# A change to a kernel

A Trainium2 kernel in raw Bass. Each change is traced through the code before it is run; then its result is given, and at the end why.

## The kernel

This version passes the check below. Parts that the changes do not touch are left out, as marked.

~~~python
from contextlib import ExitStack
import concourse.bass as bass
from concourse import mybir
F32 = mybir.dt.float32
BF16 = mybir.dt.bfloat16
I32 = mybir.dt.int32
I16 = mybir.dt.int16
ALU = mybir.AluOpType
ACT = mybir.ActivationFunctionType
AX_X = mybir.AxisListType.X
P = 128
HEADS = 8
PARTS = 3
WIN = P // PARTS
ROWS_W = WIN * PARTS
TILES = 4
ROWS = P * TILES
RING = 4
EPS = 1e-5
Z_EPS = 1e-6
CLIP = 5.0
ROUND = 1.5 * 2.0 ** 23
def graph_attention_then_sage_kernel(nc, x, src, dst, edge_attr_t, Wq, bq, Wk, bk, We, be, Wv, bv,
                                     Wl, bl, Wr, gamma, beta, out):
    N, D = x.shape
    E = src.shape[0]
    DH = D // HEADS
    KV = 2 * D
    KVQ = 3 * D
    MSG = D + HEADS
    NB = -(-(-(-E // ROWS)) // RING) * RING
    RINGS = NB // RING
    G = -(-N // ROWS)
    NT = G * TILES
    NPAD = G * ROWS
    FULL = N // P
    REST = N - FULL * P
    USED = -(-N // P)
    LASTB = NB - RING
    STRIDE = (RINGS - 2) // (G - 1)
    BPG = STRIDE * RING
    LATE = RING - 1
    QCH = NB // 4
    WHOLE = E // ROWS
    assert G % 2 == 1 and NB % 4 == 0 and QCH <= P and WHOLE > 3 * QCH and N + WIN <= NPAD and N < 2 ** 15
    assert RINGS - 2 == STRIDE * (G - 1)
    def start_of(b):
        return min(b * ROWS, E - ROWS) if isinstance(b, int) else b * ROWS
    def only_repeats(b):
        return isinstance(b, int) and repeated_partitions(b) == P
    def gathers(k, w, j):
        return w * sum(not only_repeats(b) for b in range(k, NB, RING)) + (j + 1)
    def repeated_partitions(b):
        return min(max(b * ROWS - (E - ROWS), 0), ROWS) // TILES
    kv_tab = nc.dram_tensor("kv_tab", [NPAD, KV], F32, kind="Internal").ap()
    q_tab = nc.dram_tensor("q_tab", [NPAD * PARTS, D], BF16, kind="Internal").ap()
    rel_tab = nc.dram_tensor("rel_tab", [NB, ROWS], I16, kind="Internal").ap()
    h1_tab = nc.dram_tensor("h1_tab", [NPAD, D], F32, kind="Internal").ap()
    def node_rows(table, g):
        return table[bass.ds(g * ROWS, ROWS), :].rearrange("(t p) f -> p t f", p=P)
    def edges(vec, b):
        return vec[bass.ds(start_of(b), ROWS)]
    with ExitStack() as ctx:
        def sb(name, shape, dt=F32):
            return ctx.enter_context(nc.sbuf_tensor(name, shape, dt))
        def sem(name):
            return ctx.enter_context(nc.semaphore(name))
# ... lines 68 to 91 left out
        def setup_only(columns):
            taken[0] += columns
            return h_flat[:, taken[0] - columns:taken[0]]
        rel_f = setup_only(4 * ROWS).rearrange("q (c e) -> q c e", c=4)
        dst_nat = setup_only(4 * ROWS).bitcast(I32).rearrange("q (c e) -> q c e", c=4)
        rel_nat = setup_only(2 * ROWS).bitcast(I16).rearrange("q (c e) -> q c e", c=4)
        diag_mn, diag_mx = setup_only(NB), setup_only(NB)
        base_r, span_r = setup_only(NB)[0:1, :], setup_only(NB)[0:1, :]
# ... lines 100 to 111 left out
        idx = sb("idx", [P, RING, TILES], I32)
        dst_row = sb("dst_row", [ROWS_W, RING, ROWS], I16)
        q_win = sb("q_win", [ROWS_W, RING, D], BF16)
        ea_t = sb("ea_t", [D + 1, RING, ROWS])
        sel = sb("sel", [P, 2, TILES, WIN])
        sel_t = sb("sel_t", [ROWS_W, 2, TILES, P], BF16)
# ... lines 118 to 125 left out
        normed = sb("normed", [P, 2, TILES, D])
        h_t = sb("h_t", [D + 1, 2, ROWS])
        kvq_out = sb("kvq_out", [P, 2, TILES, KVQ])
        q_out = sb("q_out", [P, 2, TILES, PARTS, D], BF16)
        q_rest = sb("q_rest", [P, 2, TILES, D])
        h_out = q_rest
        rz = sb("rz", [P, 2, TILES * HEADS])
        acc_stage = kvq_out[:, 0, :, :].rearrange("p t f -> p (t f)")[:, 0:ROWS]
        node_squares = kvq_out[:, 1, :, :].rearrange("p t f -> p (t f)")[:, 0:TILES * D].rearrange("p (t f) -> p t f", f=D)
        first_mean, mean_b, scale_b, shift_b, mean_sq = (sb(name, [P, D]) for name in (
            "first_mean", "mean_b", "scale_b", "shift_b", "mean_sq"))
        psum = ctx.enter_context(nc.psum_tensor("psum", [P, 8, 512], F32))
# ... lines 138 to 180 left out
        s_qrest = sem("s_qrest")
        s_qmid = sem("s_qmid")
        s_qlow = sem("s_qlow")
        s_kvst = [sem(f"s_kvst{k}") for k in range(2)]
        s_qst = [sem(f"s_qst{k}") for k in range(2)]
        s_e = sem("s_e")
        s_q = sem("s_q")
# ... lines 188 to 214 left out
        s_acc1 = sem("s_acc1")
        s_pass1 = sem("s_pass1")
        s_zero_ps = sem("s_zero_ps")
        s_own_ld = sem("s_own_ld")
        s_own_ps = sem("s_own_ps")
        s_own_t = sem("s_own_t")
        s_fst = sem("s_fst")
        s_own_lin = sem("s_own_lin")
        s_lin = sem("s_lin")
        s_deg_step = sem("s_deg_step")
        s_neigh = sem("s_neigh")
        s_hh = sem("s_hh")
        s_first = sem("s_first")
        s_first_step = sem("s_first_step")
        s_hc = sem("s_hc")
        s_fsq = sem("s_fsq")
        s_stat = sem("s_stat")
        s_bn_step = sem("s_bn_step")
        s_var = sem("s_var")
        s_bstd = sem("s_bstd")
        s_shift = sem("s_shift")
        s_scaled = sem("s_scaled")
        s_shifted = sem("s_shifted")
        s_o = sem("s_o")
        s_out = sem("s_out")
        CONSTS = 13
        PADDED, IOTAS, IDENTITY, ONE, ONE_ROWS, CLEARED = 1, 4, 6, 9, 13, 14
        X_FIRST, X_LOADS = 3, 4
        def passes(eng):
            eng.wait_ge(s_base, 1)
            return eng.value_load(passes_i[0:1, 0:1], min_val=1, max_val=N // WIN + 1)
        def base_of(eng, b, w):
            first = eng.value_load(base_i[0:1, bass.ds(b, 1)], min_val=0, max_val=N - 1)
            node = first + w * WIN
            return (node + (node > N) * (N - node)).with_bounds(min_val=0, max_val=N)
        def orderly(eng):
            eng.wait_ge(s_base, 1)
            return eng.value_load(orderly_i[0:1, 0:1], min_val=0, max_val=1)
        def edge_steps(eng, w, step, in_order=None, midway=(), behind=()):
            def one(b, k, j):
                step(b, k, w * NB + b, w * RINGS + j,
                     isinstance(b, int) and b == 0, isinstance(b, int) and b == NB - 1, j)
            def rings(g, i0, i1):
                with eng.Fori(i0, i1) as i:
                    j = i + (g * STRIDE + 1)
                    for k in range(RING):
                        one(j * RING + k, k, j)
            def between(stages, g):
                due = [(late, fn) for late, fn in stages if not (isinstance(g, int) and g < late)]
                if due:
                    with eng.If(in_order == 1):
                        for late, fn in due:
                            fn(g - late)
            def group_rings(g):
                if any(not (isinstance(g, int) and g < late) for late, fn in midway):
                    rings(g, 0, STRIDE // 2)
                    between(midway, g)
                    rings(g, STRIDE // 2, STRIDE)
                else:
                    rings(g, 0, STRIDE)
                between(behind, g)
            latest = max([late for late, fn in list(midway) + list(behind)], default=0)
            for k in range(RING):
                one(k, k, 0)
            for g in range(latest):
                group_rings(g)
            with eng.Fori(latest, G - 1) as g:
                group_rings(g)
            between(midway, G - 1)
            for k in range(RING):
                one(LASTB + k, k, RINGS - 1)
        def other_groups(eng, in_order, stages):
            with eng.If(in_order == 0):
                with eng.Fori(0, G - 1) as g:
                    for left, fn in stages:
                        fn(g)
                for left, fn in stages:
                    if left < 0:
                        fn(G - 1)
            most = max(left for left, fn in stages)
            if most > 0:
                for left, fn in stages:
                    if left == 0:
                        fn(G - 1)
                with eng.If(in_order == 1):
                    for g in range(G - 1 - most, G - 1):
                        for left, fn in stages:
                            if g + left >= G - 1:
                                fn(g)
            for left, fn in stages:
                if left > 0 or left == most == 0:
                    fn(G - 1)
        def added(g, turns):
            return turns * NB + 2 if turns is not None else g * BPG + (BPG + LATE + 2)
        def node_stages(eng, *stages):
            depth = max(behind for behind, fn in stages)
            start = max(2, depth + depth % 2)
            rounds = (G - start) // 2
            def apart(s):
                for behind, fn in stages:
                    if 0 <= s - behind < G:
                        fn(s - behind, (s - behind) % 2, (s - behind) // 2)
            for s in range(start):
                apart(s)
            with eng.Fori(0, rounds) as r:
                for s in (start, start + 1):
                    for behind, fn in stages:
                        fn(r * 2 + (s - behind), (s - behind) % 2, r + (s - behind) // 2)
            for s in range(start + 2 * rounds, G + depth):
                apart(s)
        def stores(k):
            return 16 * ((G + 1 - k) // 2 + 1)
        def used_rows(g, t):
            return min(max(N - g * ROWS - t * P, 0), P)
        def is_last(g):
            return isinstance(g, int) and g == G - 1
        def group(g):
            return bass.ds(g * TILES, TILES)
        block = ctx.enter_context(nc.Block())
        @block.sync
        def _(sp):
            for s, count in ((s_e, 2), (s_q, 2), (s_kq, RING), (s_kqe, 2), (s_msg, RING),
                             (s_agg, 2), (s_acc, 2), (s_agg1, RING), (s_acc1, 2), (s_sel1, 2),
                             (s_ht_ps, 2), (s_ht, 2), (s_kvq, 2), (s_kvq_out, 2), (s_qhigh, 2), (s_qrest, 2), (s_qlow, 2),
                             (s_kvst[0], 16), (s_kvst[1], 16), (s_qst[0], 16), (s_qst[1], 16),
                             (s_mt, 1), (s_hout, 1), (s_h1, 1), (s_h1st, 16),
                             (s_own_ps, 1), (s_own_t, 1), (s_own_lin, 1), (s_lin, 1), (s_hh, 1), (s_stat, 1)):
                sp.sem_inc(s, count)
            sp.dma_start(dst_nat[0:QCH, 0:3, :],
                         dst[0:3 * QCH * ROWS].rearrange("(c q e) -> q c e", c=3, e=ROWS)).then_inc(s_dst_nat, 16)
            sp.dma_start(dst_nat[0:WHOLE - 3 * QCH, 3, :],
                         dst[3 * QCH * ROWS:WHOLE * ROWS].rearrange("(q e) -> q e", e=ROWS)).then_inc(s_dst_nat, 16)
            for b in range(WHOLE, NB):
                sp.dma_start(dst_nat[b - 3 * QCH:b - 3 * QCH + 1, 3, :],
                             edges(dst, b).rearrange("(a e) -> a e", a=1)).then_inc(s_dst_nat, 16)
            tile_rows = lambda t0, t1: x[t0 * P:t1 * P, :].rearrange("(t p) f -> p t f", p=P)
            sp.dma_start(x_sb[:, 0:X_FIRST * TILES, :], tile_rows(0, X_FIRST * TILES)).then_inc(s_x_first, 16)
            row = lambda v: v.rearrange("(a d) -> a d", a=1)
            for to, of in ((wkvq[0:D, KV:KVQ], Wq), (wkvq[D:D + 1, KV:KVQ], row(bq)),
                           (wkvq[0:D, 0:D], Wk), (wkvq[0:D, D:KV], Wv), (wkvq[D:D + 1, 0:D], row(bk)),
                           (wkvq[D:D + 1, D:KV], row(bv)), (wl_in[:, :], Wl), (wr_in[:, :], Wr),
                           (we[0:D, :], We), (we[D:D + 1, :], row(be)),
                           (wr[D:D + 1, :], row(bl)), (gamma_b[:, :], row(gamma).to_broadcast([P, D])),
                           (beta_b[:, :], row(beta).to_broadcast([P, D]))):
                sp.dma_start(to, of).then_inc(s_const, 16)
            chunk = -(-(FULL - X_FIRST * TILES) // X_LOADS)
            for t0 in range(X_FIRST * TILES, FULL, chunk):
                t1 = min(t0 + chunk, FULL)
                sp.dma_start(x_sb[:, t0:t1, :], tile_rows(t0, t1)).then_inc(s_x, 16)
            sp.wait_ge(s_pool, PADDED)
            sp.dma_start(x_sb[0:REST, FULL, :], x[FULL * P:N, :]).then_inc(s_x, 16)
            sp.wait_ge(s_rel, 1)
            sp.dma_start(rel_tab.rearrange("(c q) e -> q c e", c=4), rel_nat[0:QCH, :, :]).then_inc(s_relst, 16)
            def store_kv(g, k, j):
                sp.wait_ge(s_kvq_out, g + 3)
                sp.dma_start(node_rows(kv_tab, g), kvq_out[:, k, :, 0:KV]).then_inc(s_kvst[k], 16)
            def store_q(g, k, j):
                sp.wait_ge(s_qlow, g + 3)
                sp.dma_start(q_tab[bass.ds(g * ROWS * PARTS, ROWS * PARTS), :]
                             .rearrange("(t p s) f -> p t (s f)", p=P, s=PARTS),
                             q_out[:, k, :, :, :].rearrange("p t s f -> p t (s f)")).then_inc(s_qst[k], 16)
            node_stages(sp, (0, store_kv), (1, store_q))
            with sp.Fori(0, passes(sp)) as w:
                def load(b, k, n, turn, first, last, j):
                    sp.wait_ge(s_kq, n + 1)
                    if not only_repeats(b):
                        sp.dma_start(idx[:, k, :], edges(src, b).rearrange("(p t) -> p t", t=TILES)).then_inc(s_idx[k], 16)
                    sp.wait_ge(s_msg, n + 1)
                    sp.dma_start(ea_t[0:D, k, :], edge_attr_t[:, bass.ds(start_of(b), ROWS)]).then_inc(s_ea[k], 16)
                    if first:
                        sp.wait_ge(s_relst, 16)
                        for i in range(2):
                            sp.wait_ge(s_qst[i], stores(i))
                    sp.dma_start(dst_row[:, k, :], rel_tab[bass.ds(b, 1), :]
                                 .to_broadcast([ROWS_W, ROWS])).then_inc(s_dstrow[k], 16)
                    sp.dma_start(q_win[:, k, :],
                                 q_tab[bass.ds(base_of(sp, b, w) * PARTS, ROWS_W), :]).then_inc(s_qwin[k], 16)
                edge_steps(sp, w, load)
            turns, in_order = passes(sp), orderly(sp)
            sp.wait_ge(s_msg, turns * NB + RING)
            sp.sem_inc(s_gate, 1)
            with sp.Fori(0, turns) as w:
                def load1(b, k, n, turn, first, last, j):
                    if only_repeats(b):
                        return
                    sp.wait_ge(s_agg1, n + 1)
                    sp.dma_start(idx[:, k, :], edges(src, b).rearrange("(p t) -> p t", t=TILES)).then_inc(s_idx1[k], 16)
                def load_own(g):
                    sp.wait_ge(s_h1st, 16 * (G + 1))
                    sp.wait_ge(s_own_ps, g + 1)
                    sp.sem_inc(s_gate, 1)
                    sp.dma_start(normed[:, 0, :, :], node_rows(h1_tab, g)).then_inc(s_own_ld, 16)
                edge_steps(sp, w, load1, in_order, midway=[(0, load_own)])
            other_groups(sp, in_order, [(-1, load_own)])
            def store_out(g, k, j):
                sp.wait_ge(s_o, g + 1)
                if is_last(g):
                    for t in range(TILES):
                        rows = used_rows(g, t)
                        if rows:
                            at = g * ROWS + t * P
                            sp.dma_start(out[at:at + rows, :], h_sb[0:rows, g * TILES + t, :]).then_inc(s_out, 16)
                else:
                    sp.dma_start(node_rows(out, g), h_sb[:, group(g), :]).then_inc(s_out, 16)
            node_stages(sp, (0, store_out))
            sp.wait_ge(s_out, 16 * (G - 1 + USED - (G - 1) * TILES))
        @block.gpsimd
        def _(pool):
            def made(ins, count=[0]):
                ins.then_inc(s_pool, 1)
                count[0] += 1
                pool.wait_ge(s_pool, count[0])
            made(pool.memset(x_sb[:, FULL:NT, :], 0.0))
            made(pool.iota(iota_i[:, :], pattern=[[1, WIN]], base=0, channel_multiplier=0))
            made(pool.iota(due_i, pattern=[[ROWS, G], [0, BPG]], base=0, channel_multiplier=0))
            made(pool.iota(iota_pi[:, :], pattern=[[0, 1]], base=0, channel_multiplier=1))
            made(pool.memset(ident[:, :], 0.0))
            made(pool.affine_select(out=ident[:, :], in_=ident[:, :], compare_op=ALU.not_equal, fill=1.0, base=0,
                                    pattern=[[-1, P]], channel_multiplier=1))
            made(pool.memset(ones[:, :], 1.0))
            made(pool.memset(eps[:, :], EPS))
            made(pool.memset(zero[:, :], 0.0))
            made(pool.memset(wl[:, :], 0.0))
            made(pool.memset(wl[D:D + 1, D:D + 1], 1.0))
            made(pool.memset(h_t[D:D + 1, :, :], 1.0))
            made(pool.memset(ea_t[D:D + 1, :, :], 1.0))
            made(pool.memset(acc[:, :], 0.0))
            def third_part(g, k, j):
                pool.wait_ge(s_qmid, g + 1)
                pool.sem_inc(s_gate, 1)
                pool.tensor_tensor(q_out[:, k, :, 2, :], q_rest[:, k, :, :], q_out[:, k, :, 1, :],
                                   ALU.subtract).then_inc(s_qlow, 1)
            node_stages(pool, (0, third_part))
            for k in range(2):
                pool.wait_ge(s_kvst[k], stores(k))
            with pool.Fori(0, passes(pool)) as w:
                def gather(b, k, n, turn, first, last, j):
                    if only_repeats(b):
                        return
                    pool.wait_ge(s_idx[k], gathers(k, w, j) * 16)
                    pool.sem_inc(s_gate, 1)
                    pool.wait_ge(s_msg, n + 1)
                    pool.sem_inc(s_gate, 1)
                    for t in range(TILES):
                        pool.indirect_dma_start(
                            out=kv_slot[k][:, t, :], out_offset=None, in_=kv_tab[:, :],
                            in_offset=bass.IndirectOffsetOnAxis(ap=idx[:, k, t:t + 1], axis=0)).then_inc(s_kv[k], 16)
                edge_steps(pool, w, gather)
            pool.wait_ge(s_acc0, 1)
            for k in range(RING):
                pool.memset(h1_slot[k][:, :, D:D + 1], 1.0).then_inc(s_ones_col, 1)
                pool.wait_ge(s_ones_col, k + 1)
            pool.wait_ge(s_h1st, 16 * (G + 1))
            with pool.Fori(0, passes(pool)) as w:
                def gather1(b, k, n, turn, first, last, j):
                    if only_repeats(b):
                        return
                    pool.wait_ge(s_idx1[k], gathers(k, w, j) * 16)
                    pool.sem_inc(s_gate, 1)
                    for t in range(TILES):
                        pool.indirect_dma_start(
                            out=h1_slot[k][:, t, 0:D], out_offset=None, in_=h1_tab[:, :],
                            in_offset=bass.IndirectOffsetOnAxis(ap=idx[:, k, t:t + 1], axis=0)).then_inc(s_h1g[k], 16)
                edge_steps(pool, w, gather1)
            pool.wait_ge(s_shift, 1)
            def shift(g, k, j):
                rows = h_sb[:, group(g), :]
                pool.wait_ge(s_scaled, g + 1)
                pool.sem_inc(s_gate, 1)
                pool.tensor_tensor(rows, rows, shift_b[:, :].unsqueeze(1).to_broadcast([P, TILES, D]),
                                   ALU.add).then_inc(s_shifted, 1)
            node_stages(pool, (0, shift))
        @block.tensor
        def _(pe):
# ... lines 489 to 504 left out
            def turn_normed(g, k, j):
                pe.wait_ge(s_normed, g + 1)
                pe.wait_ge(s_kvq_out, g + 1)
                for t in range(TILES):
                    mm = pe.transpose(node_banks[k][0:D, t, KVQ:KVQ + P], normed[:, k, t, :], ident[:, :])
                mm.then_inc(s_ht_ps, 1)
            def project(k, tiles):
                for t in tiles:
                    mm = pe.matmul(node_banks[k][:, t, 0:KVQ], h_t[:, k, t * P:(t + 1) * P], wkvq[:, :],
                                   start=True, stop=True)
                return mm
            def project_most(g, k, j):
                pe.wait_ge(s_ht, g + 3)
                project(k, range(TILES - 1))
            def project_last(g, k, j):
                project(k, [TILES - 1]).then_inc(s_kvq, 1)
# ... lines 521 to 523 left out
            pe.wait_ge(s_rel_out, 4)
            node_stages(pe, (3, project_most), (2, turn_normed), (3, project_last))
            pe.wait_ge(s_kvq_out, G + 2)
            turns, in_order = passes(pe), orderly(pe)
            def turn_sums(g):
                pe.wait_ge(s_mst, g + 1)
                pe.wait_ge(s_hout, g + 1)
                for t in range(TILES):
                    mm = pe.transpose(b_node[:, t * MSG:(t + 1) * MSG], acc_stage[0:MSG, t * P:(t + 1) * P],
                                      ident[0:MSG, 0:MSG])
                mm.then_inc(s_mt, 1)
            with pe.Fori(0, turns) as w:
                def aggregate(k, n):
                    pe.wait_ge(s_msg, n + 1 + RING)
                    pe.wait_ge(s_acc, n + 1)
                    for t in range(TILES):
                        mm = pe.matmul(b_agg[k % 2][0:MSG, 0:WIN], msg[:, k % 2, t, :], sel[:, k % 2, t, :],
                                       start=(t == 0), stop=(t == TILES - 1))
                    mm.then_inc(s_agg, 1)
                def step(b, k, n, turn, first, last, j):
                    edge = ea_t[:, k, :].rearrange("c (p t) -> c t p", t=TILES)
                    pe.wait_ge(s_ea[k], (turn + 1) * 16)
# ... lines 546 to 557 left out
                    if not first:
                        aggregate((k - 1) % RING, n - 1)
                    if last:
                        aggregate(k, n)
                edge_steps(pe, w, step, in_order, midway=[(1, turn_sums)])
            other_groups(pe, in_order, [(0, turn_sums)])
            def own_product(g):
                pe.wait_ge(s_own_ld, g * 16 + 16)
                pe.wait_ge(s_own_t, g + 1)
                for t in range(TILES):
                    mm = pe.transpose(b_own_t[0:D, t * P:(t + 1) * P], normed[:, 0, t, :], ident[:, :])
                mm.then_inc(s_own_ps, 1)
                pe.wait_ge(s_own_t, g + 2)
                pe.wait_ge(s_hh, g + 1)
                for t in range(TILES):
                    mm = pe.matmul(b_own[:, t * D:(t + 1) * D], h_t[:, 0, t * P:(t + 1) * P], wr[:, :],
                                   start=True, stop=True)
                mm.then_inc(s_own_lin, 1)
            def neighbour_product(g):
                pe.wait_ge(s_fst, g + 1)
                pe.wait_ge(s_hh, g + 1)
                for t in range(TILES):
                    mm = pe.matmul(b_neigh[:, t * (D + 1):(t + 1) * (D + 1)], acc_stage[0:D + 1, t * P:(t + 1) * P], wl[:, :],
                                   start=True, stop=True)
                mm.then_inc(s_lin, 1)
                if not is_last(g):
                    with pe.If(g == 0):
                        pe.wait_ge(s_hh, 2)
                        pe.matmul(b_first[:, 0:TILES * D], ones[:, :], h_sb[:, group(0), :], start=True,
                                  stop=True).then_inc(s_first, 1)
            def sum_group(g):
                pe.wait_ge(s_hc, g + 1)
                pe.wait_ge(s_fsq, g + 1)
                if is_last(g):
                    for t in range(TILES):
                        rows = used_rows(g, t)
# ... lines 594 to 607 left out
            with pe.Fori(0, turns) as w:
                def step1(b, k, n, turn, first, last, j):
                    if not only_repeats(b):
                        pe.wait_ge(s_h1g[k], gathers(k, w, j) * (16 * TILES))
                    pe.wait_ge(s_sel1, n + 3)
                    pe.wait_ge(s_acc1, n + 1)
                    for t in range(TILES):
                        mm = pe.matmul(b_agg[k % 2][0:D + 1, 0:WIN], h1_slot[k][:, t, :], sel[:, k % 2, t, :],
                                       start=(t == 0), stop=(t == TILES - 1))
                    mm.then_inc(s_agg1, 1)
# ... lines 618 to 620 left out
        def _(act):
            def deviation(k):
                return nc.scalar.activation(node_sq[:, k, :], node_sq[:, k, :], ACT.Sqrt, bias=eps[:, 0:1], scale=1.0 / D)
            act.wait_ge(s_const, 16 * CONSTS)
            nc.scalar.mul(wkvq[:, KV:KVQ], wkvq[:, KV:KVQ], float(DH) ** -0.5).then_inc(s_wq, 1)
            act.wait_ge(s_rel_t, 1)
            for c in range(4):
                nc.scalar.copy(dst_rel0[:, c * QCH:(c + 1) * QCH, :].rearrange("p q t -> p t q"),
                               bank[4 + c][:, 0:TILES * QCH].rearrange("p (t q) -> p t q", t=TILES)).then_inc(s_rel_out, 1)
            act.wait_ge(s_pool, ONE)
            def root(g, k, j):
                act.wait_ge(s_sqsum, g + 1)
                deviation(k).then_inc(s_std, 1)
            def rows_out(g, k, j):
                act.wait_ge(s_kvq, g + 3)
                act.wait_ge(s_kvst[k], (j + 1) * 16)
                act.wait_ge(s_qrest, g + 1)
                nc.scalar.copy(kvq_out[:, k, :, :], node_banks[k][:, :, 0:KVQ]).then_inc(s_kvq_out, 1)
            def square(g, k, j):
                act.wait_ge(s_cent, g + 1)
                nc.scalar.activation(squares[:, k, :, :], centred[:, k, :, :], ACT.Square).then_inc(s_sq, 1)
            def cut_off(g, k, j):
                act.wait_ge(s_ht_ps, g + 3)
                act.wait_ge(s_kvq, g + 1)
                nc.scalar.activation(h_t[0:D, k, :].rearrange("f (t p) -> f t p", p=P),
                                     node_banks[k][0:D, :, KVQ:KVQ + P], ACT.Relu).then_inc(s_ht, 1)
            def second_part(g, k, j):
                act.wait_ge(s_qrest, g + 3)
                nc.scalar.copy(q_out[:, k, :, 1, :], q_rest[:, k, :, :]).then_inc(s_qmid, 1)
            node_stages(act, (2, cut_off), (1, root), (3, rows_out), (0, square), (4, second_part))
            turns, in_order = passes(act), orderly(act)
            def stage_sums(g, turns=None):
                columns = acc[:, bass.ds(g * ROWS, ROWS)]
                act.wait_ge(s_acc, added(g, turns))
                act.wait_ge(s_mt, g + 1)
                act.sem_inc(s_gate, 1)
                nc.scalar.copy(acc_stage[0:MSG, :], columns).then_inc(s_mst, 1)
                act.wait_ge(s_mst, g + 1)
                act.sem_inc(s_gate, 1)
                nc.scalar.copy(columns, zero[0:MSG, :].to_broadcast([MSG, ROWS])).then_inc(s_clear, 1)
            def normalise(g):
                act.wait_ge(s_msq_step, g * 2 + 2)
                deviation(0).then_inc(s_mstd, 1)
                act.wait_ge(s_mrstd, g + 1)
                act.wait_ge(s_h1st, g * 16 + 16)
                for t in range(TILES):
                    made = nc.scalar.activation(normed[:, 0, t, :], centred[:, 0, t, :], ACT.Relu, scale=node_r[:, 0, t:t + 1])
                made.then_inc(s_h1, 1)
                act.wait_ge(s_h1, g + 2)
                nc.scalar.dma_start(node_rows(h1_tab, g), normed[:, 0, :, :]).then_inc(s_h1st, 16)
            with act.Fori(0, turns) as w:
                def step(b, k, n, turn, first, last, j):
                    act.wait_ge(s_clip, n + 1)
                    act.wait_ge(s_agg, n + 1)
                    nc.scalar.activation(msg[:, k % 2, :, D:MSG], score[:, :].rearrange("p (t h) -> p t h", h=HEADS),
                                         ACT.Exp).then_inc(s_exp, 1)
                edge_steps(act, w, step, in_order, midway=[(2, normalise)], behind=[(0, stage_sums)])
            other_groups(act, in_order, [(0, lambda g: stage_sums(g, turns)), (1, normalise)])
            def own_transposed(g):
                act.wait_ge(s_own_ps, g + 2)
                act.wait_ge(s_own_lin, g + 1)
                nc.scalar.copy(h_t[0:D, 0, :], b_own_t[0:D, :]).then_inc(s_own_t, 1)
            def stage_and_square(g, turns=None):
                act.wait_ge(s_acc1, added(g, turns))
                act.wait_ge(s_lin, g + 1)
                act.sem_inc(s_gate, 1)
                nc.scalar.copy(acc_stage[0:D + 1, :], acc[0:D + 1, bass.ds(g * ROWS, ROWS)]).then_inc(s_fst, 1)
                act.wait_ge(s_hc, g + 1)
                act.wait_ge(s_stat, g + 1)
                act.sem_inc(s_gate, 1)
                nc.scalar.activation(node_squares, h_sb[:, group(g), :], ACT.Square).then_inc(s_fsq, 1)
            with act.Fori(0, turns) as w:
                edge_steps(act, w, lambda b, k, n, turn, first, last, j: None, in_order,
                           midway=[(0, own_transposed)], behind=[(0, stage_and_square)])
            other_groups(act, in_order, [(-1, own_transposed), (0, lambda g: stage_and_square(g, turns))])
# ... lines 696 to 698 left out
        def _(dve):
            def per_node(v):
                return v.unsqueeze(2).to_broadcast([P, TILES, D])
            def per_feature(v):
                return v.unsqueeze(1).to_broadcast([P, TILES, D])
            def counted(s_step, before):
                count = [0]
                def step(ins):
                    count[0] += 1
                    ins.then_inc(s_step, 1)
                    dve.wait_ge(s_step, before + count[0])
                return step
            def spread(rows, k, own_step, done):
                own_step(nc.vector.reduce_sum(node_sum[:, k, :], rows, AX_X))
                dve.sem_inc(s_gate, 1)
                nc.vector.scalar_tensor_tensor(out=centred[:, k, :, :], in0=per_node(node_sum[:, k, :]), scalar=-1.0 / D,
                                               in1=rows, op0=ALU.mult, op1=ALU.add).then_inc(done, 1)
            step = counted(s_win_step, 0)
            dve.wait_ge(s_dst_nat, 16 * (2 + NB - WHOLE))
            step(nc.vector.tensor_reduce(col_mn[0:QCH, :], dst_nat[0:QCH, :, :], AX_X, ALU.min))
            step(nc.vector.tensor_reduce(col_mx[0:QCH, :], dst_nat[0:QCH, :, :], AX_X, ALU.max))
            dve.wait_ge(s_pool, IDENTITY)
            for c in range(4):
# ... lines 722 to 724 left out
            for c in range(4):
                nc.vector.tensor_scalar(rel_f[0:QCH, c, :], dst_nat[0:QCH, c, :], col_mn[0:QCH, c:c + 1],
                                        None, ALU.subtract).then_inc(s_rel_f, 1)
            dve.wait_ge(s_rel_f, 4)
            nc.vector.tensor_copy(rel_nat[0:QCH, :, :], rel_f[0:QCH, :, :]).then_inc(s_rel, 1)
            step(nc.vector.tensor_copy(iota_p, iota_pi))
            step(nc.vector.tensor_scalar(third, iota_p, (PARTS - 1) / 2.0, 1.0 / PARTS, ALU.subtract, ALU.mult))
            step(nc.vector.tensor_scalar(third, third, ROUND, None, ALU.add))
            step(nc.vector.tensor_scalar(row_node[:, :], third, ROUND, -float(WIN), ALU.subtract, ALU.add))
            nc.vector.tensor_copy(iota_w[:, :], iota_i[:, :])
            dve.wait_ge(s_bc, 1)
            step(nc.vector.tensor_copy(base_r, bank[2][0:1, 0:NB]))
            step(nc.vector.tensor_tensor(span_r, bank[3][0:1, 0:NB], base_r, ALU.subtract))
            step(nc.vector.tensor_reduce(span_m, span_r, AX_X, ALU.max))
            step(nc.vector.tensor_scalar(span_m, span_m, (WIN - 1) / 2.0, 1.0 / WIN, ALU.subtract, ALU.mult))
            step(nc.vector.tensor_scalar(span_m, span_m, ROUND, None, ALU.add))
            step(nc.vector.tensor_scalar(span_m, span_m, ROUND, 1.0, ALU.subtract, ALU.add))
            step(nc.vector.tensor_copy(passes_i[0:1, :], span_m))
            step(nc.vector.tensor_tensor(early[:, LATE:NB], due_i[:, 0:NB - LATE], base_r[:, LATE:NB], ALU.is_gt))
            step(nc.vector.tensor_reduce(early_m, early[:, LATE:NB], AX_X, ALU.max))
            step(nc.vector.tensor_tensor(early_m, early_m, span_m, ALU.add))
            nc.vector.tensor_scalar(orderly_i[0:1, :], early_m, 1.0, None, ALU.is_equal)
# ... lines 747 to 750 left out
            nc.vector.tensor_copy(wr[0:D, :], bank[0][0:D, P:P + D]).then_inc(s_wt_sb, 1)
            def sum_squares(g, k, j):
                dve.wait_ge(s_sq, g + 1)
                nc.vector.reduce_sum(node_sq[:, k, :], squares[:, k, :, :], AX_X).then_inc(s_sqsum, 1)
            def sum_features(g, k, j):
                if isinstance(g, int) and g == 0:
                    dve.wait_ge(s_x_first, 16)
                if isinstance(g, int) and g == X_FIRST:
                    dve.wait_ge(s_x, 16 * (X_LOADS + 1))
                nc.vector.reduce_sum(node_sum[:, k, :], x_sb[:, group(g), :], AX_X).then_inc(s_sum_step, 1)
            def centre(g, k, j):
                dve.wait_ge(s_sum_step, g + 1)
                dve.sem_inc(s_gate, 1)
                nc.vector.scalar_tensor_tensor(out=centred[:, k, :, :], in0=per_node(node_sum[:, k, :]), scalar=-1.0 / D,
                                               in1=x_sb[:, group(g), :], op0=ALU.mult, op1=ALU.add).then_inc(s_cent, 1)
            def factors_of(g, k, j):
                dve.wait_ge(s_std, g + 1)
                nc.vector.reciprocal(node_r[:, k, :], node_sq[:, k, :]).then_inc(s_rstd_step, 1)
            def scale(g, k, j):
                dve.wait_ge(s_rstd_step, g + 1)
                dve.wait_ge(s_ht_ps, g + 1)
                nc.vector.tensor_tensor(normed[:, k, :, :], centred[:, k, :, :], per_node(node_r[:, k, :]),
                                        ALU.mult).then_inc(s_normed, 1)
            def first_of_q(g, k, j):
                dve.wait_ge(s_kvq_out, g + 3)
                dve.wait_ge(s_qst[k], (j + 1) * 16)
                dve.sem_inc(s_gate, 1)
                nc.vector.tensor_copy(q_out[:, k, :, 0, :], kvq_out[:, k, :, KV:KVQ]).then_inc(s_qhigh, 1)
            def rest_of_q(g, k, j):
                dve.wait_ge(s_qhigh, g + 3)
                dve.wait_ge(s_qlow, g + 1)
                nc.vector.tensor_tensor(q_rest[:, k, :, :], kvq_out[:, k, :, KV:KVQ], q_out[:, k, :, 0, :],
                                        ALU.subtract).then_inc(s_qrest, 1)
            node_stages(dve, (2, scale), (0, sum_features), (1, sum_squares), (0, centre), (4, first_of_q), (1, factors_of), (4, rest_of_q))
            dve.wait_ge(s_rel_out, 4)
            step = counted(s_place_step, 0)
            for b in range(WHOLE, NB):
                rep = repeated_partitions(b)
                if rep:
                    step(nc.vector.memset(dst_rel0[0:rep, b, :], -1.0 - WIN))
            def place_windows():
                return nc.vector.tensor_scalar(dst_rel[:, :, :], dst_rel0[:, :, :], float(WIN), None, ALU.add)
            step(place_windows())
            def move_windows(done, w, turned):
                nc.vector.tensor_scalar(dst_rel[:, :, :], dst_rel[:, :, :], float(WIN), None,
                                        ALU.subtract).then_inc(done, 1)
                if turned:
                    nc.vector.tensor_scalar(row_node[:, :], row_node[:, :], float(WIN), None, ALU.add).then_inc(done, 1)
                dve.wait_ge(done, (w + 1) * (2 if turned else 1))
            def select(b, k):
                return nc.vector.tensor_tensor(
                    sel[:, k % 2, :, :], iota_w[:, :].unsqueeze(1).to_broadcast([P, TILES, WIN]),
                    dst_rel[:, bass.ds(b, 1), :].rearrange("p a t -> p (a t)").unsqueeze(2).to_broadcast([P, TILES, WIN]),
                    ALU.is_equal)
            def add_sums(b, k, w, n, rows, s_from, credit, s_done):
                at = acc[0:rows, bass.ds(base_of(dve, b, w), WIN)]
                dve.wait_ge(s_from, n + 1 + credit)
                dve.wait_ge(s_done, n + 2)
                dve.sem_inc(s_gate, 1)
                nc.vector.tensor_tensor(at, at, b_agg[k % 2][0:rows, 0:WIN], ALU.add).then_inc(s_done, 1)
            dve.wait_ge(s_pool, CLEARED)
            turns, in_order = passes(dve), orderly(dve)
# ... lines 813 to 826 left out
            def centre1(g):
                rows = x_sb[:, group(g), :]
                dve.wait_ge(s_res, g + 1)
                dve.wait_ge(s_h1, g + 1)
                dve.sem_inc(s_gate, 1)
                spread(rows, 0, counted(s_msum_step, g), s_mcent)
                dve.wait_ge(s_mcent, g + 1)
                own_step = counted(s_msq_step, g * 2)
                own_step(nc.vector.tensor_tensor(node_squares, centred[:, 0, :, :], centred[:, 0, :, :], ALU.mult))
                nc.vector.reduce_sum(node_sq[:, 0, :], node_squares, AX_X).then_inc(s_msq_step, 1)
            def factors(g):
                dve.wait_ge(s_mstd, g + 1)
                nc.vector.reciprocal(node_r[:, 0, :], node_sq[:, 0, :]).then_inc(s_mrstd, 1)
            with dve.Fori(0, turns) as w:
                move_windows(s_pass, w, True)
                def select_t(b, k, n, turn):
                    dve.wait_ge(s_dstrow[k], (turn + 1) * 16)
                    dve.wait_ge(s_q, n + 1)
                    nc.vector.tensor_scalar(sel_t[:, k % 2, :, :], dst_row[:, k, :].rearrange("w (p t) -> w t p", t=TILES),
                                            row_node[0:ROWS_W, 0:1], None, ALU.is_equal).then_inc(s_sel_t, 1)
                def step(b, k, n, turn, first, last, j):
                    if first:
                        select_t(b, k, n, turn)
# ... lines 850 to 854 left out
                    nc.vector.tensor_tensor(p3, kv_slot[k][:, :, 0:D], b_q[k % 2][:, 0:TILES * D]
                                            .rearrange("p (t f) -> p t f", f=D), ALU.mult).then_inc(s_kq, 1)
                    if not last:
                        select_t(b + 1, (k + 1) % RING, n + 1, turn + (k + 1) // RING)
                    dve.wait_ge(s_e, n + 3)
# ... lines 860 to 868 left out
                    dve.wait_ge(s_dot, n + 1)
                    nc.vector.tensor_scalar(score[:, :], score[:, :], -CLIP, CLIP, ALU.max, ALU.min).then_inc(s_clip, 1)
                    dve.wait_ge(s_exp, n + 1)
                    nc.vector.tensor_tensor(heads(msg[:, k % 2, :, 0:D]), heads(kv_slot[k][:, :, D:KV]),
                                            msg[:, k % 2, :, D:MSG].unsqueeze(3).to_broadcast([P, TILES, HEADS, DH]),
                                            ALU.mult).then_inc(s_msg, 1)
                    if last:
                        add_sums(b, k, w, n, MSG, s_agg, 2, s_acc)
                edge_steps(dve, w, step, in_order, midway=[(1, add_means), (2, factors)], behind=[(1, centre1)])
# ... lines 878 to 880 left out
            def second_layer(g):
# ... lines 882 to 884 left out
                dve.wait_ge(s_lin, g + 2)
                own_step(nc.vector.tensor_scalar(node_sum[:, 0, :].unsqueeze(2), products[:, :, D:D + 1], 1.0, None, ALU.max))
                own_step(nc.vector.reciprocal(node_r[:, 0, :], node_sum[:, 0, :]))
                nc.vector.tensor_tensor(centred[:, 0, :, :], products[:, :, 0:D], per_node(node_r[:, 0, :]),
# ... lines 889 to 891 left out
                nc.vector.tensor_tensor(rows, b_own[:, 0:TILES * D].rearrange("p (t f) -> p t f", f=D), centred[:, 0, :, :],
                                        ALU.add).then_inc(s_hh, 1)
                if not is_last(g):
                    with dve.If(g == 0):
                        first_step = counted(s_first_step, 0)
                        dve.wait_ge(s_first, 1)
                        first_step(nc.vector.reduce_sum(first_mean[:, :], over_tiles(b_first), AX_X))
                        first_step(nc.vector.tensor_scalar(first_mean[:, :], first_mean[:, :], 1.0 / ROWS, None, ALU.mult))
                dve.wait_ge(s_hh, g + 2)
                dve.sem_inc(s_gate, 1)
                nc.vector.tensor_tensor(rows, rows, per_feature(first_mean[:, :]), ALU.subtract).then_inc(s_hc, 1)
            def over_tiles(sums):
                return sums[:, 0:TILES * D].rearrange("p (t f) -> p f t", f=D)
            nc.vector.memset(b_sum[:, 0:TILES * D], 0.0)
            nc.vector.memset(b_sum_sq[:, 0:TILES * D], 0.0).then_inc(s_zero_ps, 1)
            dve.wait_ge(s_clear, G)
            with dve.Fori(0, turns) as w:
                move_windows(s_pass1, w, False)
                def step1(b, k, n, turn, first, last, j):
                    dve.wait_ge(s_agg1, n + 3)
                    dve.sem_inc(s_gate, 1)
                    select(b, k).then_inc(s_sel1, 1)
                    if not first:
                        add_sums(b - 1, (k - 1) % RING, w, n - 1, D + 1, s_agg1, RING, s_acc1)
                    if last:
                        add_sums(b, k, w, n, D + 1, s_agg1, RING, s_acc1)
                edge_steps(dve, w, step1, in_order, behind=[(0, second_layer)])
# ... lines 919 to 925 left out
            nc.vector.scalar_tensor_tensor(out=scale_b[:, :], in0=scale_b[:, :], scalar=1.0 / N, in1=mean_sq[:, :],
                                           op0=ALU.mult, op1=ALU.subtract).then_inc(s_var, 1)
            dve.wait_ge(s_const, 16 * CONSTS)
            dve.wait_ge(s_bstd, 1)
            step(nc.vector.reciprocal(scale_b[:, :], scale_b[:, :]))
            step(nc.vector.tensor_tensor(scale_b[:, :], scale_b[:, :], gamma_b[:, :], ALU.mult))
            step(nc.vector.tensor_tensor(mean_b[:, :], mean_b[:, :], scale_b[:, :], ALU.mult))
            nc.vector.tensor_tensor(shift_b[:, :], beta_b[:, :], mean_b[:, :], ALU.subtract).then_inc(s_shift, 1)
            def scale_h(g, k, j):
                rows = h_sb[:, group(g), :]
                nc.vector.tensor_tensor(rows, rows, per_feature(scale_b[:, :]), ALU.mult).then_inc(s_scaled, 1)
            def finish(g, k, j):
                rows = h_sb[:, group(g), :]
                dve.wait_ge(s_shifted, g + 1)
                dve.sem_inc(s_gate, 1)
                nc.vector.scalar_tensor_tensor(out=rows, in0=rows, scalar=0.0, in1=x_sb[:, group(g), :],
                                               op0=ALU.max, op1=ALU.add).then_inc(s_o, 1)
            node_stages(dve, (0, scale_h), (2, finish))
_INS = ['x', 'src', 'dst', 'edge_attr_96', 'L0_gnn_Wq', 'L0_gnn_bq', 'L0_gnn_Wk', 'L0_gnn_bk', 'L0_gnn_We', 'L0_gnn_be',
        'L0_gnn_Wv', 'L0_gnn_bv', 'L1_gnn_Wl', 'L1_gnn_bl', 'L1_gnn_Wr', 'L1_gnn_gamma', 'L1_gnn_beta']
def kernel(**inputs):
# ... lines 947 to 952 left out
    for name in _INS:
# ... lines 954 to 956 left out
        args.append(nc.dram_tensor(f"in_{name}_dram", a.shape, _mybir.dt.from_np(a.dtype), kind="ExternalInput").ap())
    out = nc.dram_tensor("out_0_dram", arrays["in_x_dram"].shape, _mybir.dt.float32, kind="ExternalOutput").ap()
    graph_attention_then_sage_kernel(nc, *args, out)
    r = _run(nc, [arrays], core_ids=[0])
    return r.results[0]["out_0_dram"]
~~~

## The check

Each version is built for the chip and then run in the instruction-level simulator with its race detector on. The run must end, and the outputs must be finite and agree with the reference within bounds. A version can fail by a data race, a semaphore race, a deadlock, NaN or inf, wrong values, a read of memory that it has not written, or a refusal by the build. The simulator fills memory that was never written with NaN and refuses most reads of bytes that still belong to an earlier tile.

## Change 1, to the kernel above

~~~diff
--- before.py
+++ after.py
@@ -239,7 +239,7 @@
         s_out = sem("s_out")
         CONSTS = 13
         PADDED, IOTAS, IDENTITY, ONE, ONE_ROWS, CLEARED = 1, 4, 6, 9, 13, 14
-        X_FIRST, X_LOADS = 3, 4
+        X_FIRST, X_LOADS = 8, 4
         def passes(eng):
             eng.wait_ge(s_base, 1)
             return eng.value_load(passes_i[0:1, 0:1], min_val=1, max_val=N // WIN + 1)
@@ -368,12 +368,7 @@
             def store_kv(g, k, j):
                 sp.wait_ge(s_kvq_out, g + 3)
                 sp.dma_start(node_rows(kv_tab, g), kvq_out[:, k, :, 0:KV]).then_inc(s_kvst[k], 16)
-            def store_q(g, k, j):
-                sp.wait_ge(s_qlow, g + 3)
-                sp.dma_start(q_tab[bass.ds(g * ROWS * PARTS, ROWS * PARTS), :]
-                             .rearrange("(t p s) f -> p t (s f)", p=P, s=PARTS),
-                             q_out[:, k, :, :, :].rearrange("p t s f -> p t (s f)")).then_inc(s_qst[k], 16)
-            node_stages(sp, (0, store_kv), (1, store_q))
+            node_stages(sp, (0, store_kv))
             with sp.Fori(0, passes(sp)) as w:
                 def load(b, k, n, turn, first, last, j):
                     sp.wait_ge(s_kq, n + 1)
@@ -440,6 +435,8 @@
             made(pool.memset(ea_t[D:D + 1, :, :], 1.0))
             made(pool.memset(acc[:, :], 0.0))
             def third_part(g, k, j):
+                if is_last(g):
+                    return
                 pool.wait_ge(s_qmid, g + 1)
                 pool.sem_inc(s_gate, 1)
                 pool.tensor_tensor(q_out[:, k, :, 2, :], q_rest[:, k, :, :], q_out[:, k, :, 1, :],
@@ -647,7 +644,12 @@
             def second_part(g, k, j):
                 act.wait_ge(s_qrest, g + 3)
                 nc.scalar.copy(q_out[:, k, :, 1, :], q_rest[:, k, :, :]).then_inc(s_qmid, 1)
-            node_stages(act, (2, cut_off), (1, root), (3, rows_out), (0, square), (4, second_part))
+            def store_q(g, k, j):
+                act.wait_ge(s_qlow, g + 3)
+                nc.scalar.dma_start(q_tab[bass.ds(g * ROWS * PARTS, ROWS * PARTS), :]
+                                    .rearrange("(t p s) f -> p t (s f)", p=P, s=PARTS),
+                                    q_out[:, k, :, :, :].rearrange("p t s f -> p t (s f)")).then_inc(s_qst[k], 16)
+            node_stages(act, (2, cut_off), (1, root), (3, rows_out), (5, store_q), (0, square), (4, second_part))
             turns, in_order = passes(act), orderly(act)
             def stage_sums(g, turns=None):
                 columns = acc[:, bass.ds(g * ROWS, ROWS)]
@@ -782,6 +784,10 @@
                 nc.vector.tensor_tensor(q_rest[:, k, :, :], kvq_out[:, k, :, KV:KVQ], q_out[:, k, :, 0, :],
                                         ALU.subtract).then_inc(s_qrest, 1)
             node_stages(dve, (2, scale), (0, sum_features), (1, sum_squares), (0, centre), (4, first_of_q), (1, factors_of), (4, rest_of_q))
+            last, k = G - 1, (G - 1) % 2
+            dve.wait_ge(s_qmid, last + 1)
+            nc.vector.tensor_tensor(q_out[:, k, :, 2, :], q_rest[:, k, :, :], q_out[:, k, :, 1, :],
+                                    ALU.subtract).then_inc(s_qlow, 1)
             dve.wait_ge(s_rel_out, 4)
             step = counted(s_place_step, 0)
             for b in range(WHOLE, NB):
~~~

### Trace

1. Hunks in order.
   - `X_FIRST` goes from 3 to 8. It sets the tile range of the first `x` load, `chunk`, the start of the later loads, and the test in `sum_features`. Buffer `x_sb`; semaphores `s_x_first`, `s_x`.
   - sync loses `store_q`. Buffers `q_out`, `q_tab`; semaphores `s_qlow`, `s_qst`.
   - `third_part` on gpsimd returns early for the last group. Buffer `q_out` part 2; semaphores `s_qmid`, `s_qlow`.
   - scalar gains `store_q` at depth 5, between `rows_out` and `square`.
   - vector gains one subtract for the last group after its `node_stages`, incrementing `s_qlow`.

2. Loads of `x`. The first DMA now fills tiles 0 to 31, that is groups 0 to 7, and raises `s_x_first` by 16. The rest go out in the loop `for t0 in range(X_FIRST * TILES, FULL, chunk)`, plus the `REST` rows, all on `s_x`. These fill groups 8 and up.

3. Readers of those groups. In the node phase vector reads `x_sb[:, group(g), :]` in `sum_features` and `centre`. The only printed wait on `s_x` is `if isinstance(g, int) and g == X_FIRST: dve.wait_ge(s_x, 16 * (X_LOADS + 1))`. Question: is `g` a Python integer when it reaches 8? In vector's `node_stages` the deepest stage is 4, so `start = max(2, 4 + 0) = 4`. The calls `apart(0)` to `apart(3)` pass `sum_features` the integers 0, 1, 2, 3. With the old constant 3, the last of these met the test. After that the `Fori` passes `r * 2 + (s - behind)`, a runtime value, so `isinstance` is false.

4. Where the loop ends. `G` is odd, so `rounds = (G - 4) // 2 = (G - 5) / 2`, and the tail starts at `4 + 2 * rounds = G - 1`. The tail's only valid integer for `sum_features` is `G - 1`. Integer 8 therefore occurs only if `G = 9`. N is not printed, so the size needs another route. `setup_only` takes 4·512 + 4·512 + 2·512 = 5120 columns plus 4·NB from `h_flat`, which by its name is the flat `h_sb` (its line is left out). `b_node` holds TILES·MSG columns, which in one 512-column bank gives D + 8 <= 128, so D <= 120. With `G = 9`, NT = 36 and `h_sb` would hold at most 36·120 = 4320 columns, too few. So `G` is at least 11, and group 8 is handled inside the loop at s = 4 + 4, r = 2. The test is never true, and the wait on `s_x` is not issued at all in this phase.

5. Does some other wait order the late loads before vector's reads? Vector's earlier waits include `s_dst_nat`, `s_pool`, `s_rel_f`, `s_bc` and, in `sum_features`, `s_x_first`. None of these counts the late loads. `s_pool` covers the memset of `x_sb[:, FULL:NT, :]`, but the `REST` DMA comes after that memset. Scalar's `s_const` wait covers weights only. Sync issues the late loads before `store_kv`, but issue is not completion: the Trainium skill's DMA page says completion is not FIFO per issuing engine, and that the full semaphore increment is the ordering available. PE lines 489 to 504 and some others are left out and not relied on; the wait removed is the one that the printed code kept for this purpose.
   At r = 2 vector issues `reduce_sum(node_sum[:, 0, :], x_sb[:, group(g), :], AX_X)` on tiles 32 to 35, while the DMA that writes those tiles has no wait on `s_x` behind it. This is a read against a write with no wait on `s_x` between them, on every schedule. If the data arrived late, the read would also meet unwritten bytes, but 8 groups of work and much setup precede it, so the bytes have probably landed.

6. `store_q` on scalar. Depth 5 gives `start = max(2, 5 + 1) = 6`, an even number, and the tail again begins at `G - 1`. For s = 6, `store_q` gets g = r·2 + 1 and k = 1, correct parity. At step s scalar waits `s_qlow >= g + 3` for g = s - 5. That needs `third_part(g)`, which needs `second_part(g)`, issued at step s - 1. Vector's `first_of_q(g + 2)` waits for this store's `s_qst` at vector step g + 6, while scalar issues it at g + 5. `rows_out(g + 2)`, just ahead of it at step g + 5, needs `s_qrest >= g + 3`, met by `rest_of_q(g)` at vector step g + 4. The chain moves forward and no cycle forms.

7. Three incrementers of `s_qlow`. Sync adds 2, gpsimd adds 1 for each of groups 0 to G - 2, vector adds the last. Could vector's increment meet `store_q(G - 2)`'s wait of G + 1 in place of gpsimd's? Vector first waits `s_qmid >= G`, which needs `second_part(G - 1)`. Scalar issues that at step G + 3, after `store_q(G - 2)` in the same step has passed its wait. So gpsimd's G - 1 increments precede vector's, and `store_q(G - 1)` waits for G + 2, the exact total.

8. Vector's new subtract. `last = G - 1` and k = 0. Its `q_rest` input is vector's own write, but `second_part(G - 1)` waited `s_qrest >= G + 2` before raising `s_qmid`, so the write has completed. `q_out[:, 0, :, 1, :]` is covered by the same wait. The destination's earlier reader, the store of group G - 3, was awaited by `first_of_q(G - 1)` on `s_qst[0]`. All operands are SBUF, F32 and BF16, as in the gpsimd form, and start at partition 0. On gpsimd, depth 0 leaves `G - 1` as an integer in the tail, so `is_last` fires once and the group is subtracted exactly once.

9. Removed sync block. Sync still waits `s_qst[i]` for `stores(i)` before the first `q_win` load; scalar's DMAs raise the same semaphores by the same 16. Stores on one `s_qst[k]` stay serial, because group g's `first_of_q` waits for the store of g - 2 before the next can be issued. That closes.

10. Weighing. The moved store and the split of `s_qlow` hold. The constant does not: 8 lies past vector's unrolled integers 0 to 3, so the guard for the late `x` loads disappears, and vector reads tiles 32 and up with no wait on `s_x`. With the race detector on, the forecast is a data race on `x_sb`, met in the node phase before any value could be compared. A hang would need `G = 9`, which step 4 makes unlikely.

Verdict before the run: it fails with a data race (chance of passing: 4 in 100).

### Result

The version failed with a semaphore race.

~~~text
SemaphoreRace: The program ends on core 0 but no engine of the core is ordered after these semaphore increments. Wait for each on core 0 before the program ends (a plain Pool drain also waits for Pool's own DMAs):
  semaphore $102 s_x: SP (I-106) (incremented it to 80)
~~~

## Trying a fix

Steps 3 to 5 found this fault: the wait on `s_x` for `16 * (X_LOADS + 1)` = 80 is never issued. SP's I-106, which raised `s_x` to 80, is therefore awaited by no engine. The repair issues that wait when the runtime `g` equals 8.

~~~diff
--- before.py
+++ after.py
@@ -758,6 +758,10 @@
                 if isinstance(g, int) and g == 0:
                     dve.wait_ge(s_x_first, 16)
-                if isinstance(g, int) and g == X_FIRST:
-                    dve.wait_ge(s_x, 16 * (X_LOADS + 1))
+                if isinstance(g, int):
+                    if g == X_FIRST:
+                        dve.wait_ge(s_x, 16 * (X_LOADS + 1))
+                else:
+                    with dve.If(g == X_FIRST):
+                        dve.wait_ge(s_x, 16 * (X_LOADS + 1))
                 nc.vector.reduce_sum(node_sum[:, k, :], x_sb[:, group(g), :], AX_X).then_inc(s_sum_step, 1)
             def centre(g, k, j):
~~~

Group 8 falls in vector's `Fori`, so the branch is taken once, before the first read of tiles 32 and up, and every later read follows it in vector's queue. The message's 80 confirms five increments, so the wait can be met. The new risks are a branch on `r * 2 + (s - behind)`, close in form to the printed `dve.If(g == 0)`, and a fault in the moved `store_q` that stayed hidden. Both look small. Chance of passing: 82 in 100.

The patched version passed the check.

The run confirms that the check passes once vector waits for the late loads at group 8; it was not run on a chip. The patch cures the fault: vector's reads of tiles 32 and up now follow the full count. It keeps `X_FIRST = 8` and leaves groups 0 to 7 free of the wait on `s_x`, and it adds a branch on `g` in the loop. The unrolled call for group 3 could hold the wait too, but groups 3 to 7 would then wait for loads that they do not read.

## Why change 1 failed

The rule is the message's: some engine has to be ordered after a DMA's semaphore increment, here the one that took `s_x` to 80, before the program ends. Before the change, `X_FIRST = 3` equalled the last integer that vector's `node_stages` passes to `sum_features` ahead of its loop, so the guarded wait was issued at group 3, ahead of the first read of the late tiles.

Here the unfinished semaphore alone is the checker's concern.

The trace in hindsight. Steps 3 and 4 found the cause: the guard never fires and "the wait on `s_x` is not issued at all in this phase". One miss is in step 10, which moved straight to "a data race on `x_sb`" as the failure and never asked what becomes of a semaphore that is incremented and not awaited. The check lists a semaphore race among its failures, so that outcome deserved weighing beside the data race. Step 5's finding that no wait on `s_x` comes between the write and the read stands; what the message does not bear out is step 10's forecast of which failure would be reported.

Steps 6 to 9, on `store_q` and the split of `s_qlow`, agree with the run: the patched version keeps those moved lines and passes.

To carry over. When a constant feeds a guard of the form `isinstance(g, int) and g == C`, check that the unrolled integers still include C; if not, its wait vanishes, and unless another wait does its work, both the guarded data and the semaphore left without a waiter must be weighed as failures.
